# A change to a kernel

A Trainium2 kernel in raw Bass. Each change is traced through the code before it is run; then its result is given, and at the end why.

## The inputs

The reference program's inputs, by name, type and shape:

~~~text
x: float32 [4, 384, 56, 56]
L0_conv_w_v: float32 [384, 1, 3, 3]
L0_conv_b_v: float32 [384]
L0_conv_w_q: float32 [384, 1, 3, 3]
L0_conv_b_q: float32 [384]
L0_conv_w_k: float32 [384, 1, 3, 3]
L0_conv_b_k: float32 [384]
L0_conv_w_off1: float32 [384, 1, 3, 3]
L0_conv_b_off1: float32 [384]
L0_conv_ln_g: float32 [384]
L0_conv_ln_b: float32 [384]
L0_conv_w_off2: float32 [2, 384]
L0_conv_w_out: float32 [384, 384]
L1_conv_qkv_w: float32 [384, 1152]
L1_conv_proj_w: float32 [384, 384]
L1_conv_proj_b: float32 [384]
L1_conv_ln_g: float32 [384]
L1_conv_ln_b: float32 [384]
L1_conv_fc1_w: float32 [384, 1536]
L1_conv_fc1_b: float32 [1536]
L1_conv_fc2_w: float32 [1536, 384]
L1_conv_fc2_b: float32 [384]
~~~

## The kernel

This version passes the check below. Parts that the changes do not touch are left out, as marked.

~~~python
import numpy as np
import concourse.bass as bass
from concourse import mybir
from contextlib import ExitStack
F32 = mybir.dt.float32
F32R = mybir.dt.float32r
I32 = mybir.dt.int32
ALU = mybir.AluOpType
ACT = mybir.ActivationFunctionType
AX = mybir.AxisListType
P = 128
C, H, W = 384, 56, 56
KC = C // P
L = H * W
STRIPS = 7
RS = H // STRIPS
T = RS * W
SUB = 4
TS = T // SUB
# ... lines 20 to 25 left out
NH1, HD = 8, 48
# ... lines 27 to 29 left out
WOFF = (0, 144, 336)
# ... lines 31 to 34 left out
def constants():
# ... lines 36 to 40 left out
    for k, (lo, hi) in enumerate(WIN):
        same = (P * k + np.arange(P))[:, None] // HD == np.arange(lo, hi)[None, :] // HD
        head1[:, WOFF[k]:WOFF[k] + hi - lo] = same * f(1.0 / np.pi)
    hsel = (ch[:, None] // HD == np.arange(NH1)[None, :]).astype(f).reshape(KC, P, NH1).transpose(1, 0, 2)
# ... lines 45 to 55 left out
def build(nc, d, out):
# ... lines 57 to 64 left out
    v1_d = scratch("v1_scr", (L, C))
    x1_v = x1_d.rearrange("b (k p) l -> b p k l", p=P)
# ... lines 67 to 70 left out
    with ctx:
# ... lines 72 to 75 left out
        def sb(name, shape, dt=F32, at=top):
            size = int(np.prod(shape[1:])) * 4
            t = nc.alloc_sbuf_tensor_at(name, shape, dt, offset=at[0])
            at[0] += (size + 31) // 32 * 32
            assert at[0] <= limit, (name, at[0], limit)
            return t
# ... lines 82 to 102 left out
        IXF, IX = sb("IXF", [TK, 2, STRIPS]), sb("IX", [TK, 2, STRIPS], I32)
        AB = sb("AB", [P, WTOT])
        shared = top[0]
        at = [shared]
        W2TH, W2TL = sb("W2TH", [P, KC, C], F32R, at=at), sb("W2TL", [P, KC, C], F32R, at=at)
        after_w2t = at[0]
        KT7 = sb("KT7", [TK, STRIPS, C], at=at)
        G7 = sb("G7", [TK, STRIPS, 2, 2, C], at=at)
        VS = sb("VS", [TK, 2, C], at=at)
        MT = sb("MT", [P, KC, P], at=at)
        woT, head0 = sb("woT", [P, KC, C], at=at), sb("head0_s", [P, P], at=at)
        at = [after_w2t]
        CQ, CX = sb("CQ", [P, 2, KC, T], at=at), sb("CX", [P, 2, KC, T], at=at)
        CH, CL = sb("CH", [P, KC, T], F32R, at=at), sb("CL", [P, KC, T], F32R, at=at)
# ... lines 117 to 134 stand in the diff
        KT, LN = sb("KT", [TK, C], at=at), sb("LN", [TK, C], at=at)
        olng, olnb = sb("olng", [TK, C], at=at), sb("olnb", [TK, C], at=at)
# ... lines 137 to 143 stand in the diff
        QQ = sb("QQ", [P, SUB * C], at=at)
        V = sb("V", [TS, SUB, C], at=at)
        OT = sb("OT", [P, KC, T], at=at)
        S = sb("S", [P, 2, T], at=at)
        SH, SL = sb("SH", [P, 3, T], F32R, at=at), sb("SL", [P, 3, T], F32R, at=at)
        MH = sb("MH", [P, KC, T], F32R, at=at)
        ML = sb("ML", [P, KC, T], F32R, at=at)
        Y = sb("Y", [P, KC, T], at=at)
        DH, DL = sb("DH", [TS, SUB, TS], F32R, at=at), sb("DL", [TS, SUB, TS], F32R, at=at)
        o1r = sb("o1r", [TS, P], F32R, at=at)
        xbn, xag = sb("xbn", [TS, SUB, 6], at=at), sb("xag", [TS, SUB, 2], at=at)
        rve, rr = sb("rve", [TS, SUB], at=at), sb("rr", [TS, SUB], at=at)
        rh, rl = sb("rh", [TS, SUB], F32R, at=at), sb("rl", [TS, SUB], at=at)
        qn, rq = sb("qn", [TS, SUB * NH1], at=at), sb("rq", [TS, SUB * NH1], at=at)
        on, ro = sb("on", [TS, SUB * NH1], at=at), sb("ro", [TS, SUB * NH1], at=at)
        OS = QQ[0:TS, :]
        assert at[0] >= after_zero
        XR = sb("XR", [P, KC, RS + 2, W], at=at)
        XG = sb("XG", [P, KC, RS + 2, W + 2], at=at)
        VA, QA = sb("VA", [P, KC, T], at=at), sb("QA", [P, KC, T], at=at)
        VT = sb("VT", [TS, 2, C], at=at)
        bank = [ctx.enter_context(nc.psum_tensor(f"bank{i}", [P, 512], F32)) for i in range(8)]
        stage_done = sem("stage_done")
        held = sem("held")
        names = """const_ld stg_ld0 stg_ld1 stg_h stg_used set_sum set_ctr set_bias set_ones set_ps set_bst pair_z wkv_st
            x0_ld0 x0_ld1 x0bn grp_ld gn_st gn_mm gn_s1 gn_d gn_dev gn_mm2 gn_v1 gn_v2 gn_rstd gn_nb gn_coef
            off_ld xr1_ld xg1 edged1 o0 k0 oa ka otp ktp kt_ev kt_st obn_s oag_s orv_s orr_s ln1 ln2 ln_s gelu dots off_put
            xr2_ld xg2 edged2 v0 q0 va qa vtp vt_ev q_st pair_st0 pair_st1
# ... lines 172 to 178 stand in the diff
        names += [f"gath{t}" for t in range(STRIPS)]
        s = {n: sem("s_" + n) for n in names}
        def slot_uses(t, slots):
            return len(range(t % slots, STRIPS, slots)), t // slots + 1
        def slot_at(b, t, slots, each):
            per, upto = slot_uses(t, slots)
# ... lines 185 to 191 stand in the diff
        def stage_end(eng, n):
            alone(eng)
            eng.drain().then_inc(stage_done, 1)
            eng.wait_ge(stage_done, n * 5 + 5)
            alone(eng)
        STAGES = 5
        def stage(b, i):
            return b * STAGES + 3 + i
        def strip_px(t):
            return bass.ts(t, T)
        CONSTS = 12
        @block.sync
        def _(sp):
# ... lines 205 to 226 left out
            sp.dma_start(pair_d[0, 0:C].rearrange("(a c) -> a c", a=3), zero[0:3, :]).then_inc(s["pair_z"], 16)
            sp.dma_start(pair_d[L, C:2 * C].rearrange("(a c) -> a c", a=3), zero[0:3, :]).then_inc(s["pair_z"], 16)
# ... lines 229 to 233 left out
            sp.dma_start(wkv_d[0], WKVH[:, :, :].bitcast(F32)).then_inc(s["wkv_st"], 16)
            sp.dma_start(wkv_d[1], WKVL[:, :, :].bitcast(F32)).then_inc(s["wkv_st"], 16)
# ... lines 236 to 241 left out
            def load_strip(g, t, which):
                sp.dma_start(XR[:, :, :, :], xin_v[g, :, :, bass.ds(t * RS, RS + 2), :]).then_inc(s[f"xr{which}_ld"], 16)
            def strip_read(m, which):
                sp.wait_ge(s[f"xg{which}"], m * KC + KC)
            def store_keys(t, m):
                sp.wait_ge(s["kt_ev"], HEAD + m + 1)
                sp.dma_start(kt_d[bass.ts(t, TK), :], KT[:, :]).then_inc(s["kt_st"], 16)
            def store_values(t, m):
                for u in range(SUB):
                    sp.wait_ge(s["vt_ev"], HEAD + m * SUB + u + 1)
                    for half in range(2):
                        sp.dma_start(pair_d[bass.ds(t * T + (u * TS + 1 - half), TS), half * C:(half + 1) * C],
                                     VT[:, u % 2, :]).then_inc(s[f"pair_st{u % 2}"], 16)
            def store_queries(t, m):
                sp.wait_ge(s["qa"], HEAD + m * 24 + 24)
                alone(sp)
                sp.dma_start(q_v[:, :, strip_px(t)], QA[:, :, :]).then_inc(s["q_st"], 16)
            load_offset_tables()
            load_strip(0, 0, 1)
            with sp.Fori(0, STRIPS - 1) as t:
                strip_read(t, 1)
                load_strip(0, t + 1, 1)
                store_keys(t, t)
            store_keys(STRIPS - 1, STRIPS - 1)
            sp.wait_ge(s["kt_st"], HEAD + 16 * STRIPS)
            stage_end(sp, 1)
            load_strip(0, 0, 2)
            with sp.Fori(0, STRIPS - 1) as t:
                strip_read(t, 2)
                load_strip(0, t + 1, 2)
# ... lines 272 to 281 left out
            def image(b, nxt):
# ... lines 283 to 287 left out
                for t in range(STRIPS):
# ... lines 289 to 291 left out
                    if t >= 2:
                        sp.wait_ge(s[f"x1_st{t % 2}"], slot_at(b, t - 2, 2, 16))
                        alone(sp)
# ... lines 295 to 299 left out
                    if t == 1:
                        sp.dma_start(WKVH[:, :, :].bitcast(F32), wkv_d[0]).then_inc(s["wkv_ld"], 16)
                        sp.dma_start(WKVL[:, :, :].bitcast(F32), wkv_d[1]).then_inc(s["wkv_ld"], 16)
                    if t >= 1:
                        sp.wait_ge(s["x1a"], (b * STRIPS + t) * KC)
                        sp.dma_start(x1_v[b, :, :, (t - 1) * T:t * T], CX[:, (t - 1) % 2, :, :]).then_inc(s[f"x1_st{(t - 1) % 2}"], 16)
                sp.wait_ge(s["x1a"], (b * STRIPS + STRIPS) * KC)
                sp.dma_start(x1_v[b, :, :, (STRIPS - 1) * T:L], CX[:, (STRIPS - 1) % 2, :, :]).then_inc(s[f"x1_st{(STRIPS - 1) % 2}"], 16)
                for t in range(STRIPS - 2, STRIPS):
                    sp.wait_ge(s[f"x1_st{t % 2}"], slot_at(b, t, 2, 16))
                    alone(sp)
                stage_end(sp, stage(b, 1))
                n0 = b * STRIPS
                sp.dma_start(X[:, :, :], x1_v[b, :, :, 0:T]).then_inc(s["kv_ld"], 16)
# ... lines 314 to 334 stand in the diff
                stage_end(sp, stage(b, 2))
                stage_end(sp, stage(b, 3))
                def load_pre(t):
                    sp.dma_start(X[:, :, :], x1_v[b, :, :, strip_px(t)]).then_inc(s["x_ld"], 16)
                def load_v(t):
                    sp.dma_start(V[:, :, :], v1_d[bass.ts(t, T), :].rearrange("(s p) c -> p s c", p=TS)).then_inc(s["v_ld"], 16)
                def load_res(t):
                    sp.dma_start(Y[:, :, :], x1_v[b, :, :, strip_px(t)]).then_inc(s["y_ld"], 16)
                def store_out(t, n):
                    sp.wait_ge(s["y_s"], n * KC + KC)
                    sp.dma_start(out_v[b, :, :, strip_px(t)], Y[:, :, :]).then_inc(s["y_st"], 16)
                load_pre(0)
                load_v(0)
                load_res(0)
                if nxt:
                    load_strip(b + 1, 0, 2)
                sp.wait_ge(s["xrl"], n0 + 1)
                load_pre(1)
                if nxt:
                    strip_read(n0 + STRIPS, 2)
                    load_strip(b + 1, 1, 2)
# ... lines 356 to 359 left out
                with sp.Fori(1, STRIPS - 1) as t:
# ... lines 361 to 365 left out
                    if nxt:
                        strip_read(n + STRIPS, 2)
                        load_strip(b + 1, t + 1, 2)
# ... lines 369 to 375 left out
                nl = n0 + STRIPS - 1
                if nxt:
                    store_queries(STRIPS - 2, nl + STRIPS - 1)
                store_out(STRIPS - 2, nl - 1)
                sp.wait_ge(s["y_st"], nl * 16)
                load_res(STRIPS - 1)
                if nxt:
                    store_values(STRIPS - 1, nl + STRIPS)
                    store_queries(STRIPS - 1, nl + STRIPS)
                store_out(STRIPS - 1, nl)
                sp.wait_ge(s["y_st"], nl * 16 + 16)
# ... lines 387 to 389 left out
            with sp.Fori(0, B - 1) as b:
# ... lines 391 to 393 left out
        def _(pool):
# ... lines 395 to 398 left out
            pool.memset(zero[:, :], 0.0).then_inc(s["set_ones"], 1)
# ... lines 400 to 403 left out
            def offset_rstd(m):
                pool.wait_ge(s["orv_s"], m + 1)
                pool.tensor_tensor(orv[:, 1:2], orv[:, 0:1], nhalf[0:TK, 0:1], ALU.pow).then_inc(s["orr_s"], 1)
            def gather(g):
                pool.wait_ge(s["ixi"], g + 1)
                alone(pool)
                for t in range(STRIPS):
                    for r in range(2):
                        pool.indirect_dma_start(
                            out=G7[:, t, r, :, :].rearrange("p a c -> p (a c)"), out_offset=None,
                            in_=pair_d, in_offset=bass.IndirectOffsetOnAxis(ap=IX[:, r, t:t + 1], axis=0),
                        ).then_inc(s[f"gath{t}"], 16)
                for t in range(STRIPS):
                    pool.wait_ge(s[f"gath{t}"], g * 32 + 32)
                    alone(pool)
            gn_rstd(0)
            stage_end(pool, 0)
            with pool.Fori(0, STRIPS) as t:
                offset_rstd(t)
            stage_end(pool, 1)
            stage_end(pool, 2)
            def image(b, nxt):
                gather(b)
                stage_end(pool, stage(b, 0))
                pool.memset(zero[:, :], 0.0)
                gn_rstd(b + 1)
# ... lines 430 to 440 stand in the diff
                    n = b * STRIPS + t
                    pool.wait_ge(s["rve_s"], n + 1)
                    pool.tensor_tensor(rr[:, :], rve[:, :], nhalf[0:TS, 0:SUB], ALU.pow).then_inc(s["rr_s"], 1)
                    pool.wait_ge(s["qn_s"], n + 1)
                    pool.tensor_tensor(rq[:, :], qn[:, :], nhalf[0:TS, :], ALU.pow).then_inc(s["rq_s"], 1)
                    pool.wait_ge(s["o_red"], n + 1)
                    pool.tensor_tensor(ro[:, :], on[:, :], nhalf[0:TS, :], ALU.pow).then_inc(s["ro_s"], 1)
                stage_end(pool, stage(b, 4))
            with pool.Fori(0, B - 1) as b:
                image(b, True)
            image(B - 1, False)
        @block.tensor
        def _(pe):
            mm, tr = pe.matmul, pe.transpose
# ... lines 455 to 457 left out
            for j in range(JC):
                for k in range(KC):
                    last = mm(bank[0][:, j:j + 1], stg[0][:, k * HID + j * P:k * HID + (j + 1) * P], lnb[:, k:k + 1],
# ... lines 461 to 463 left out
            for q in range(3):
                for k in range(KC):
                    last = mm(bank[1 + q][:, :], ones[:, :], stg[0][:, k * HID + q * 512:k * HID + (q + 1) * 512],
                              start=(k == 0), stop=(k == KC - 1))
            last.then_inc(s["set_ps"], 1)
            def gn_groups(g):
                pe.wait_ge(s["grp_ld"], g * 16 + 16)
                pe.wait_ge(s["gn_st"], g + 1)
                for ko in range(KC):
                    for ki in range(KC):
                        last = mm(bank[0][:, 4 * ko:4 * ko + 4], grp[:, ki, ko * P:(ko + 1) * P],
# ... lines 475 to 477 left out
                for ko in range(KC):
                    for ki in range(KC):
                        last = mm(bank[1][:, 4 * ko:4 * ko + 4], grp[:, ki, ko * P:(ko + 1) * P],
                                  gdev[:, ki, :, :].rearrange("p s c -> p (s c)"), start=(ki == 0), stop=(ki == KC - 1))
                last.then_inc(s["gn_mm2"], 1)
            def three_pass(o, wh, wl, xh, xl, first, stop):
                mm(o, wh, xh, start=first, stop=False)
                mm(o, wh, xl, start=False, stop=False)
                return mm(o, wl, xh, start=False, stop=stop)
# ... lines 487 to 492 left out
            def turn_keys(m):
                pe.wait_ge(s["ka"], HEAD + m * 24 + 24)
                pe.wait_ge(s["ln1"], m + 1)
                for k in range(KC):
                    last = tr(bank[7][0:TK, k * P:(k + 1) * P], KA[:, k, :], ident[:, :])
                last.then_inc(s["ktp"], 1)
# ... lines 499 to 509 left out
            with pe.Fori(0, STRIPS) as t:
                turn_offset(t)
                turn_keys(t)
            stage_end(pe, 1)
            with pe.Fori(0, STRIPS) as t:
# ... lines 515 to 518 left out
            def image(b, nxt):
                pe.wait_ge(s["b_ld"], b * 48 + 48)
                for t in range(STRIPS):
                    pe.wait_ge(s["vs_s"], b * STRIPS + t + 1)
                    for k in range(KC):
                        last = mm(bank[k][:, 0:P], VS[:, t % 2, k * P:(k + 1) * P], KT7[:, t, k * P:(k + 1) * P],
# ... lines 525 to 527 left out
                for k in range(KC):
                    last = mm(bank[3 + k][:, 0:C], MT[:, k, :], woT[:, k, :], start=True, stop=True)
# ... lines 530 to 544 left out
                KB, VB, ATB = (0, 1, 2), (3, 4, 5), 6
                mm(bank[ATB][:, 0:WTOT], zero[:, :], head1[:, :], start=True, stop=False, skip_group_check=True)
                def kv(n, u):
                    if u == 0:
                        pe.wait_ge(s["kxl"], n + 1)
                        pe.wait_ge(s["kxh"], n + 1)
                    for bk, c0, free, sg in ((KB, 0, "k_ev", "k_mm"), (VB, C, "v_ev", "v_mm")):
                        if u == 3:
                            pe.wait_ge(s[free], HEAD + n * SUB + 1)
                        elif u == 0:
                            pe.wait_ge(s[free], HEAD + n * SUB)
                        p = bank[bk[u % 3]][0:TS, 0:C]
                        for k in range(KC):
                            xh, xl = XH[:, k, u * TS:(u + 1) * TS], XL[:, k, u * TS:(u + 1) * TS]
                            mm(p, xh, WKVH[:, k, c0:c0 + C], start=(k == 0), stop=False)
# ... lines 560 to 590 stand in the diff
                def turn_x(n, u):
                    if u == 0:
                        pe.wait_ge(s["xs"], n * KC + KC)
                    if u == 3:
                        pe.wait_ge(s["bn_s"], n * SUB + 1)
                    for k in range(KC):
                        last = tr(bank[CB[u % 3]][0:TS, k * P:(k + 1) * P], X[:, k, u * TS:(u + 1) * TS], ident[:, :])
                    last.then_inc(s["xt_mm"], 1)
                def query(n, o):
                    if o == 0:
                        pe.wait_ge(s["xl"], n + 1)
                        pe.wait_ge(s["xh"], n + 1)
                        pe.wait_ge(s["bn_s"], n * SUB + 2)
                    if o == 1:
# ... lines 605 to 612 left out
                def spread_r(n):
# ... lines 614 to 616 left out
                    for u in range(SUB):
                        mm(bank[6][:, u * TS:(u + 1) * TS], o1r[:, :], DH[:, u, :], start=True, stop=False)
                        last = mm(bank[6][:, u * TS:(u + 1) * TS], o1r[:, :], DL[:, u, :], start=False, stop=True)
                    last.then_inc(s["rb_mm"], 1)
                def query_norms(n):
                    pe.wait_ge(s["q_ev"], n * KC + 2)
                    pe.wait_ge(s["qq"], n * KC + KC)
                    for u in range(SUB):
                        for k in range(KC):
                            last = mm(bank[7][0:TS, u * NH1:(u + 1) * NH1], QQ[:, k * T + u * TS:k * T + (u + 1) * TS],
                                      hsel[:, k, :], start=(k == 0), stop=(k == KC - 1))
                    last.then_inc(s["qs_mm"], 1)
                def attend(n, u):
# ... lines 630 to 638 left out
                    for k, (lo, hi) in enumerate(WIN):
                        last = mm(p[0:TS, lo:hi], Q[:, k, u * TS:(u + 1) * TS], AB[:, WOFF[k]:WOFF[k] + hi - lo],
                                  start=(k == 0), stop=(k == KC - 1), skip_group_check=True)
                    last.then_inc(s["qa_mm"], 1)
                def fc1(n, j):
# ... lines 644 to 646 left out
                    pe.wait_ge(s["s_s"], HEAD + n * JC + (j - 1))
# ... lines 648 to 652 left out
                def fc2(n, j, first):
                    pe.wait_ge(s["sl"], HEAD + n * JC + j + 1)
                    pe.wait_ge(s["sh"], n * JC + j + 1)
                    if j == 0 and not first:
# ... lines 657 to 660 left out
                    last.then_inc(s["f2"], 1)
# ... lines 662 to 699 left out
                def tile(n, first, last):
# ... lines 701 to 703 left out
                    if not first:
# ... lines 705 to 708 left out
                    fc2(n, 0, first)
                    fc1(n, 3)
                    if first:
                        pe.wait_ge(s["o_sc"], n * SUB + SUB)
                    turn_o(n, not first)
                    fc2(n, 1, first)
# ... lines 715 to 718 left out
                    fc2(n, 2, first)
                    fc1(n, 5)
                    for i in range(3, JC):
                        if not last and 2 <= i - 1 <= 6:
                            pre(n + 1, i - 1)
                        fc2(n, i, first)
# ... lines 725 to 738 left out
                with pe.Fori(1, STRIPS - 1) as t:
# ... lines 740 to 746 left out
            with pe.Fori(0, B - 1) as b:
# ... lines 748 to 750 left out
        def _(act):
            fn = act.activation
            act.wait_ge(s["const_ld"], CONSTS * 16)
            def lead(dst, src):
                fn(dst, src, ACT.Copy).then_inc(s["stg_h"], 1)
# ... lines 756 to 762 left out
            lead(WKVH[:, :, :], qkv[:, :, C:3 * C])
            act.wait_ge(s["stg_ld1"], 32)
            lead(WPH[:, :, :], stg[1][:, 0:KC * C].rearrange("p (k n) -> p k n", k=KC))
            stage_end(act, 0)
            def normalise(m, which, accs):
                act.wait_ge(s[f"xr{which}_ld"], m * 16 + 16)
                for acc in accs:
                    act.wait_ge(s[acc], HEAD + m * 24)
                for k in range(KC):
                    fn(XG[:, k, :, 1:W + 1], XR[:, k, :, :], ACT.Identity, bias=coefB[:, k, 0:1],
                       scale=coefA[:, k, 0:1]).then_inc(s[f"xg{which}"], 1)
            def centre_tap(m, acc, conv, st, which, used, value, sg):
                rows, cols = (RS, W) if st == 1 else (SR, WK)
                act.wait_ge(s[used], value)
                for k in range(KC):
                    act.wait_ge(s[f"xg{which}"], m * KC + k + 1)
# ... lines 779 to 787 stand in the diff
                fn(LN[:, :], LN[:, :], ACT.Gelu).then_inc(s["gelu"], 1)
            def keys_out(m):
                act.wait_ge(s["ktp"], HEAD + m + 1)
                act.wait_ge(s["kt_st"], HEAD + m * 16)
                fn(KT[:, :], bank[7][0:TK, 0:C], ACT.Copy).then_inc(s["kt_ev"], 1)
            def values_start(m):
                centre_tap(m, VA, 0, 1, 2, "vtp", HEAD + m * SUB, "v0")
            def queries_start(m):
                centre_tap(m, QA, 1, 1, 2, "q_st", HEAD + m * 16, "q0")
            def values_out(m, u):
                act.wait_ge(s["vtp"], HEAD + m * SUB + u + 1)
                act.wait_ge(s[f"pair_st{u % 2}"], HEAD + m * 64 + (u // 2) * 32)
                fn(VT[:, u % 2, :], bank[(6, 7, 5, 6)[u]][0:TS, 0:C], ACT.Copy).then_inc(s["vt_ev"], 1)
            def tanh(g):
# ... lines 802 to 807 stand in the diff
            stage_end(act, 1)
            tanh(0)
            with act.Fori(0, STRIPS) as t:
                normalise(t, 2, ("va", "qa"))
                values_start(t)
                queries_start(t)
                for u in range(SUB):
                    values_out(t, u)
            stage_end(act, 2)
            def image(b, nxt):
                stage_end(act, stage(b, 0))
                for t in range(STRIPS):
                    act.wait_ge(s[f"cq_ld{t % 2}"], slot_at(b, t, 2, 16))
                    if t >= 1:
                        act.wait_ge(s["y0"], (b * STRIPS + t) * KC)
                    fn(CH[:, :, :], CQ[:, t % 2, :, :], ACT.Copy).then_inc(s["ch"], 1)
                stage_end(act, stage(b, 1))
                def norm_in(n, ld, sg):
                    act.wait_ge(s[ld], n * 16 + 16)
# ... lines 827 to 858 stand in the diff
                stage_end(act, stage(b, 3))
                def query_out(n, o):
                    act.wait_ge(s["q_mm"], n * KC + o + 1)
                    p = bank[(6, 7, 5)[o]][:, 0:T]
                    fn(Q[:, o, :], p, ACT.Copy).then_inc(s["q_ev"], 1)
                    fn(QQ[:, o * T:(o + 1) * T], p, ACT.Square).then_inc(s["qq"], 1)
                def silu(n, j):
                    act.wait_ge(s["f1"], n * JC + j + 1)
                    act.wait_ge(s["sl"], HEAD + n * JC + j - 1)
                    fn(S[:, j % 2, :], bank[j % 2][:, 0:T], ACT.Silu, bias=b1p[:, j:j + 1]).then_inc(s["s_s"], 1)
                    act.wait_ge(s["f2"], HEAD + n * JC + j - 2)
                    act.wait_ge(s["s_s"], HEAD + n * JC + j + 1)
                    fn(SH[:, j % 3, :], S[:, j % 2, :], ACT.Copy).then_inc(s["sh"], 1)
                def o_square(n):
                    act.wait_ge(s["o_mx"], n + 1)
                    fn(OS, V[:, :, :].rearrange("p s c -> p (s c)"), ACT.Square).then_inc(s["o_sq"], 1)
                def mid_h(n):
                    act.wait_ge(s["mid"], n * KC + KC)
                    fn(MH[:, :, :], OT[:, :, :], ACT.Copy).then_inc(s["mh"], 1)
                def tile(n, first, last):
                    m = n + STRIPS
                    if not first:
# ... lines 881 to 888 left out
                    if not last:
                        norm_in(n + 1, "x_ld", "xs")
                    silu(n, 3)
                    if not first:
                        act.wait_ge(s["ml"], n)
                    for k in range(KC):
                        act.wait_ge(s["ot_mm"], n * KC + k + 1)
                        fn(OT[:, k, :], bank[5 + k][:, 0:T], ACT.Copy).then_inc(s["ot_ev"], 1)
# ... lines 897 to 915 left out
                norm_in(n0, "x_ld", "xs")
# ... lines 917 to 920 left out
                with act.Fori(1, STRIPS - 1) as t:
# ... lines 922 to 925 left out
            with act.Fori(0, B - 1) as b:
# ... lines 927 to 929 left out
        def _(dve):
# ... lines 931 to 956 left out
            tt(WKVL[:, :, :], qkv[:, :, C:3 * C], f(WKVH[:, :, :]), ALU.subtract).then_inc(s["stg_used"], 1)
            dve.wait_ge(s["stg_h"], 5)
            tt(WPL[:, :, :], stg[1][:, 0:KC * C].rearrange("p (k n) -> p k n", k=KC), f(WPH[:, :, :]), ALU.subtract)
            def strip_stats(g, t):
                dve.wait_ge(s[f"x0_ld{t % 2}"], slot_at(g, t, 2, 16))
# ... lines 962 to 989 left out
            alone(dve)
            gn_coefs(0)
            stage_end(dve, 0)
            def edges(t, m, which):
                dve.wait_ge(s[f"xg{which}"], m * KC + KC)
                ts_(XG[:, :, 0, 1:W + 1], XG[:, :, 0, 1:W + 1], edge[:, 0, bass.ds(t, 1)], None, ALU.mult)
                ts_(XG[:, :, RS + 1, 1:W + 1], XG[:, :, RS + 1, 1:W + 1], edge[:, 1, bass.ds(t, 1)], None,
                    ALU.mult).then_inc(s[f"edged{which}"], 1)
                dve.wait_ge(s[f"edged{which}"], m + 1)
            def taps(m, acc, conv, st, start, sg, first, count):
                rows, cols = (RS, W) if st == 1 else (SR, WK)
                for q in range(first, first + count):
# ... lines 1002 to 1010 left out
            def offset_taps(m, first, count):
                taps(m, OA, 3, 2, "o0", "oa", first, count)
            def key_taps(m, first, count):
                taps(m, KA, 2, 2, "k0", "ka", first, count)
            def value_taps(m, first, count):
                taps(m, VA, 0, 1, "v0", "va", first, count)
            def query_taps(m, first, count):
                taps(m, QA, 1, 1, "q0", "qa", first, count)
            def offset_stats(m):
                dve.wait_ge(s["otp"], HEAD + m + 1)
                dve.bn_stats(obn[:, :], bank[7][0:TK, 0:C]).then_inc(s["obn_s"], 1)
                dve.wait_ge(s["obn_s"], m + 1)
                alone(dve)
                dve.bn_aggr(oag[:, :], obn[:, :]).then_inc(s["oag_s"], 1)
                dve.wait_ge(s["oag_s"], m + 1)
                ts_(orv[:, 0:1], oag[:, 1:2], EPS_LN, None, ALU.add).then_inc(s["orv_s"], 1)
            def offset_norm(m):
                dve.wait_ge(s["orr_s"], m + 1)
                dve.wait_ge(s["dots"], HEAD + m * 2)
                ts_(LN[:, :], bank[7][0:TK, 0:C], oag[:, 0:1], orv[:, 1:2], ALU.subtract, ALU.mult).then_inc(s["ln1"], 1)
                dve.wait_ge(s["ln1"], m + 1)
                tt(LN[:, :], LN[:, :], olng[:, :], ALU.mult).then_inc(s["ln2"], 1)
                dve.wait_ge(s["ln2"], m + 1)
                tt(LN[:, :], LN[:, :], olnb[:, :], ALU.add).then_inc(s["ln_s"], 1)
            def offset_dots(t, m):
                dve.wait_ge(s["gelu"], m + 1)
                dve.wait_ge(s["off_put"], HEAD + m)
                for p in range(2):
                    dve.wait_ge(s["dots"], HEAD + m * 2 + p - 1)
                    dve.tensor_tensor_reduce(out=prod[:, p, :], in0=LN[:, :], in1=woff2[:, p, :], scale=1.0, scalar=0.0,
                                             op0=ALU.mult, op1=ALU.add, accum_out=dot[:, p:p + 1]).then_inc(s["dots"], 1)
                dve.wait_ge(s["dots"], HEAD + m * 2 + 2)
                cp(OFF[:, bass.ds(t, 1), :].rearrange("p a c -> p (a c)"), dot[:, :]).then_inc(s["off_put"], 1)
# ... lines 1044 to 1075 left out
            alone(dve)
            with dve.Fori(0, STRIPS) as t:
                edges(t, t, 1)
                offset_taps(t, 0, 24)
                key_taps(t, 0, 12)
                offset_stats(t)
                key_taps(t, 12, 6)
                offset_norm(t)
                key_taps(t, 18, 6)
                offset_dots(t, t)
            stage_end(dve, 1)
            sampling_points(0)
            with dve.Fori(0, STRIPS) as t:
                edges(t, t, 2)
# ... lines 1090 to 1092 left out
            def image(b, nxt):
# ... lines 1094 to 1115 left out
                for t in range(STRIPS + 1):
# ... lines 1117 to 1119 left out
                    if t >= 1:
                        u = t - 1
                        dve.wait_ge(s[f"cx_ld{u % 2}"], slot_at(b, u, 2, 16))
# ... lines 1123 to 1128 left out
                        last.then_inc(s["x1bn"], 1)
                        if nxt:
                            strip_stats(b + 1, u)
                dve.wait_ge(s["x1bn"], b * STRIPS + STRIPS)
                if nxt:
                    dve.wait_ge(s["x0bn"], (b + 2) * STRIPS)
                alone(dve)
                gn_coefs(b + 1)
                stage_end(dve, stage(b, 1))
                n0 = b * STRIPS
                def kv_split(n, first):
                    dve.wait_ge(s["kxs"], n * KC + KC)
                    if not first:
                        dve.wait_ge(s["v_mm"], n * SUB)
# ... lines 1143 to 1187 stand in the diff
                if nxt:
                    sampling_points(b + 1)
                stage_end(dve, stage(b, 3))
                def split_x(n):
                    dve.wait_ge(s["xs"], n * KC + KC)
                    cp(XH[:, :, :], X[:, :, :]).then_inc(s["xh"], 1)
                    dve.wait_ge(s["xh"], n + 1)
                    tt(XL[:, :, :], X[:, :, :], f(XH[:, :, :]), ALU.subtract).then_inc(s["xl"], 1)
                def token_stats(n, u):
                    dve.wait_ge(s["xt_mm"], n * SUB + u + 1)
                    dve.bn_stats(xbn[:, u, :], bank[(5, 6, 7, 5)[u]][0:TS, 0:C]).then_inc(s["bn_s"], 1)
                def token_var(n):
                    dve.wait_ge(s["bn_s"], n * SUB + SUB)
                    alone(dve)
# ... lines 1202 to 1215 left out
                def scale_x(n):
                    dve.wait_ge(s["rb_mm"], n + 1)
                    tt(X[:, :, :], X[:, :, :], bank[6][:, 0:T].unsqueeze(1).to_broadcast([P, KC, T]), ALU.mult).then_inc(s["xsr"], 1)
# ... lines 1219 to 1221 left out
                def heads(ap):
                    return ap.rearrange("p (h c) -> p h c", c=HD)
                def o_scale(n, u):
# ... lines 1225 to 1227 left out
                    r = rq[:, u * NH1:(u + 1) * NH1].unsqueeze(2).to_broadcast([TS, NH1, HD])
# ... lines 1229 to 1234 left out
                def o_norm(n):
                    dve.wait_ge(s["o_sq"], n + 1)
                    dve.tensor_reduce(on[:, :], heads(OS), AX.X, ALU.add).then_inc(s["o_red"], 1)
                def o_final(n):
                    dve.wait_ge(s["ro_s"], n + 1)
                    v = heads(V[:, :, :].rearrange("p s c -> p (s c)"))
                    tt(v, v, ro[:, :].unsqueeze(2).to_broadcast([TS, SUB * NH1, HD]), ALU.mult).then_inc(s["o_fin"], 1)
                def split_xr(n, first):
                    dve.wait_ge(s["xsr"], n + 1)
                    if not first:
                        dve.wait_ge(s["f1"], n * JC)
                    cp(XRH[:, :, :], X[:, :, :]).then_inc(s["xrh"], 1)
                    dve.wait_ge(s["xrh"], n + 1)
                    tt(XRL[:, :, :], X[:, :, :], f(XRH[:, :, :]), ALU.subtract).then_inc(s["xrl"], 1)
                def split_s(n, j):
                    dve.wait_ge(s["sh"], n * JC + j + 1)
                    tt(SL[:, j % 3, :], S[:, j % 2, :], f(SH[:, j % 3, :]), ALU.subtract).then_inc(s["sl"], 1)
                def middle(n):
                    dve.wait_ge(s["ot_ev"], n * KC + KC)
                    dve.wait_ge(s["f2"], HEAD + n * JC + JC)
# ... lines 1255 to 1263 left out
                def tile(t, n, first, last):
                    m = n + STRIPS
                    if not first:
# ... lines 1267 to 1269 left out
                    if nxt:
                        edges(t, m, 2)
# ... lines 1272 to 1275 left out
                    if not first:
# ... lines 1277 to 1343 left out
                with dve.Fori(1, STRIPS - 1) as t:
# ... lines 1345 to 1349 left out
            with dve.Fori(0, B - 1) as b:
# ... lines 1351 to 1390 left out
~~~

## The check

Each version is built for the chip and then run in the instruction-level simulator with its race detector on. The run must end, and the outputs must be finite and agree with the reference within bounds. A version can fail by a data race, a semaphore race, a deadlock, NaN or inf, wrong values, a read of memory that it has not written, or a refusal by the build. The simulator fills memory that was never written with NaN and refuses most reads of bytes that still belong to an earlier tile. The race detector takes semaphore waits and drains, with what follows from them, as order. Queue order serves between TensorE's matmuls and transposes, except in the row-tile case below; on another engine it does not order a compute instruction's write after an earlier compute instruction's read, whatever the distance. It also counts as data races, when nothing orders them, two engines on one PSUM bank and 32-partition quadrant, reads included; two matmuls from different row tiles of one tiling mode into one bank and quadrant; and two Pool instructions in which different Q7 cores both read or both write the same 16 partitions, the cores being counted from each operand's start partition. A wait on an engine's compute instruction covers its earlier compute instructions. Most reads of SBUF or PSUM bytes last written under another tensor's name are refused, padding included.

## Change 1, to the kernel above

~~~diff
--- before.py
+++ after.py
@@ -117,18 +117,15 @@
         X0S = sb("X0S", [P, 2, KC, T], at=at)
         grp = sb("grp_s", [P, KC, C], at=at)
         ones = sb("ones", [P, P], at=at)
-        WKVH, WKVL = sb("WKVH", [P, KC, 2 * C], F32R, at=at), sb("WKVL", [P, KC, 2 * C], F32R, at=at)
-        wkv_at = at[0] - 2 * KC * 2 * C * 4
-        zero = sb("zero", [P, P], at=at)
-        after_zero = at[0]
+        front_end = at[0]
         at = [shared]
         stg = [sb("stg0", [P, KC * HID], at=at), sb("stg1", [P, KC * HID], at=at)]
-        assert at[0] <= wkv_at - (KC * C + P + 2 * KC * T) * 4
+        assert at[0] <= front_end - (KC * C + P + 2 * KC * T) * 4
         at = [shared]
         X = sb("X", [P, KC, T], at=at)
         XH, XL = sb("XH", [P, KC, T], F32R, at=at), sb("XL", [P, KC, T], F32R, at=at)
         base1 = at[0]
-        K1, V1 = sb("K1", [TS, SUB, C], at=at), sb("V1", [TS, SUB, C], at=at)
+        K1, V1 = sb("K1", [TS, 2, SUB, C], at=at), sb("V1", [TS, 2, SUB, C], at=at)
         KS = sb("KS", [TS, SUB, C], at=at)
         kn, rk = sb("kn", [TS, SUB * NH1], at=at), sb("rk", [TS, SUB * NH1], at=at)
         KA, OA = sb("KA", [P, KC, TK], at=at), sb("OA", [P, KC, TK], at=at)
@@ -137,7 +134,10 @@
         woff2, prod = sb("woff2", [TK, 2, C], at=at), sb("prod", [TK, 2, C], at=at)
         obn, oag, orv = sb("obn", [TK, 6], at=at), sb("oag", [TK, 2], at=at), sb("orv", [TK, 2], at=at)
         dot = sb("dot", [TK, 2], at=at)
-        assert at[0] <= wkv_at
+        at = [max(at[0], front_end)]
+        WKVH, WKVL = sb("WKVH", [P, KC, 2 * C], F32R, at=at), sb("WKVL", [P, KC, 2 * C], F32R, at=at)
+        zero = sb("zero", [P, P], at=at)
+        after_zero = at[0]
         at = [base1]
         XRH, XRL = sb("XRH", [P, KC, T], F32R, at=at), sb("XRL", [P, KC, T], F32R, at=at)
         Q = sb("Q", [P, KC, T], at=at)
@@ -172,7 +172,7 @@
             offr tanh_s point w4s ixi
             b_ld vs_ch vs_s mt_mm mt_ev w2_mm w2_ev
             cq_ld0 cq_ld1 cx_ld0 cx_ld1 ch cl y0 x1a x1bn x1_st0 x1_st1 wkv_ld
-            kv_ld kxs kxh kxl k_mm v_mm k_sq k_ev v_ev k_red k_rs k_hat v1_st at_mm ab_s
+            kv_ld kxs kxh kxl k_mm v_mm k_sq k_ev v_ev k_red k_rs k_hat v1_st0 v1_st1 at_mm ab_s
             x_ld v_ld y_ld y_st xs xh xl xt_mm bn_s ag_s rve_s rr_s rh_s rl_s dg rb_mm xsr xrh xrl
             q_mm q_ev qq qs_mm qn_s rq_s qa_mm o_sc o_mx o_sq o_red ro_s o_fin ot_mm ot_ev
             f1 s_s sh sl f2 mid mh ml pj y_s""".split()
@@ -185,7 +185,7 @@
             return b * (per * each) + upto * each
         HEAD = 16
         ahead = """otp ktp oa ka kt_ev kt_st dots off_put va qa vtp vt_ev q_st pair_st0 pair_st1
-            at_mm k_hat v1_st k_ev v_ev s_s sl f2""".split()
+            at_mm k_red k_hat v1_st0 v1_st1 k_ev v_ev s_s sl f2""".split()
         block = ctx.enter_context(nc.Block())
         def alone(eng):
             eng.sem_inc(held, 1)
@@ -314,21 +314,22 @@
                 if nxt:
                     load_strip(b + 1, 0, 1)
                     load_offset_tables()
-                def store_v1(t, n):
+                for t in range(STRIPS):
+                    n, m = n0 + t, n0 + STRIPS + t
+                    if t < STRIPS - 1:
+                        sp.wait_ge(s["kxl"], n + 1)
+                        sp.dma_start(X[:, :, :], x1_v[b, :, :, (t + 1) * T:(t + 2) * T]).then_inc(s["kv_ld"], 16)
+                        if nxt:
+                            strip_read(m, 1)
+                            load_strip(b + 1, t + 1, 1)
+                    if nxt and t >= 1:
+                        store_keys(t - 1, m - 1)
                     sp.wait_ge(s["v_ev"], HEAD + n * SUB + SUB)
-                    sp.dma_start(v1_d[bass.ts(t, T), :].rearrange("(s p) c -> p s c", p=TS), V1[:, :, :]).then_inc(s["v1_st"], 16)
-                with sp.Fori(0, STRIPS - 1) as t:
-                    n = b * STRIPS + t
-                    sp.wait_ge(s["kxl"], n + 1)
-                    sp.dma_start(X[:, :, :], x1_v[b, :, :, strip_px(t + 1)]).then_inc(s["kv_ld"], 16)
-                    if nxt:
-                        strip_read(n + STRIPS, 1)
-                        load_strip(b + 1, t + 1, 1)
-                    store_v1(t, n)
-                    if nxt:
-                        store_keys(t, n + STRIPS)
-                store_v1(STRIPS - 1, n0 + STRIPS - 1)
-                sp.wait_ge(s["v1_st"], HEAD + (b + 1) * (16 * STRIPS))
+                    sp.dma_start(v1_d[t * T:(t + 1) * T, :].rearrange("(s p) c -> p s c", p=TS),
+                                 V1[:, t % 2, :, :]).then_inc(s[f"v1_st{t % 2}"], 16)
+                for t in range(STRIPS - 2, STRIPS):
+                    sp.wait_ge(s[f"v1_st{t % 2}"], HEAD + slot_at(b, t, 2, 16))
+                    alone(sp)
                 if nxt:
                     store_keys(STRIPS - 1, n0 + (2 * STRIPS - 1))
                     sp.wait_ge(s["kt_st"], HEAD + (b + 2) * (16 * STRIPS))
@@ -430,11 +431,11 @@
                 stage_end(pool, stage(b, 1))
                 with pool.Fori(0, STRIPS) as t:
                     n = b * STRIPS + t
+                    if nxt:
+                        offset_rstd(n + STRIPS)
                     for h, (lo, hi) in enumerate(((0, 24), (24, 32))):
-                        pool.wait_ge(s["k_red"], n * 2 + h + 1)
+                        pool.wait_ge(s["k_red"], HEAD + n * 2 + h + 1)
                         pool.tensor_tensor(rk[:, lo:hi], kn[:, lo:hi], nhalf[0:TS, lo:hi], ALU.pow).then_inc(s["k_rs"], 1)
-                    if nxt:
-                        offset_rstd(n + STRIPS)
                 stage_end(pool, stage(b, 2))
                 stage_end(pool, stage(b, 3))
                 with pool.Fori(0, STRIPS) as t:
@@ -560,31 +561,34 @@
                             mm(p, xh, WKVL[:, k, c0:c0 + C], start=False, stop=False)
                             last = mm(p, xl, WKVH[:, k, c0:c0 + C], start=False, stop=(k == KC - 1))
                         last.then_inc(s[sg], 1)
-                def state(n):
+                def state(n, slot):
                     pe.wait_ge(s["k_hat"], HEAD + n * 2 + 2)
                     pe.wait_ge(s["v_ev"], HEAD + n * SUB + SUB)
                     for u in range(SUB):
                         for k, (lo, hi) in enumerate(WIN):
-                            last = mm(bank[ATB][:, WOFF[k]:WOFF[k] + hi - lo], K1[:, u, k * P:(k + 1) * P], V1[:, u, lo:hi],
+                            last = mm(bank[ATB][:, WOFF[k]:WOFF[k] + hi - lo], K1[:, slot, u, k * P:(k + 1) * P], V1[:, slot, u, lo:hi],
                                       start=False, stop=False, skip_group_check=True)
                     last.then_inc(s["at_mm"], 1)
                 n0 = b * STRIPS
-                def kv_tile(n, first):
+                def kv_tile(n, slot, first):
                     kv(n, 0)
+                    if nxt and not first:
+                        turn_keys(n + (STRIPS - 1))
                     kv(n, 1)
                     kv(n, 2)
-                    if not first:
-                        state(n - 1)
                     if nxt:
                         turn_offset(n + STRIPS)
                     kv(n, 3)
-                    if nxt:
-                        turn_keys(n + STRIPS)
+                    if not first:
+                        state(n - 1, 1 - slot)
                 pe.wait_ge(s["wkv_ld"], b * 32 + 32)
-                kv_tile(n0, True)
-                with pe.Fori(1, STRIPS) as t:
-                    kv_tile(b * STRIPS + t, False)
-                state(n0 + STRIPS - 1)
+                kv_tile(n0, 0, True)
+                with pe.Fori(0, STRIPS // 2) as h:
+                    kv_tile(b * STRIPS + h * 2 + 1, 1, False)
+                    kv_tile(b * STRIPS + h * 2 + 2, 0, False)
+                if nxt:
+                    turn_keys(n0 + 2 * STRIPS - 1)
+                state(n0 + STRIPS - 1, 0)
                 stage_end(pe, stage(b, 2))
                 stage_end(pe, stage(b, 3))
                 CB = (5, 6, 7)
@@ -779,9 +783,10 @@
                     fn(acc[:, k, :].rearrange("p (r w) -> p r w", w=cols),
                        XG[:, k, 1:2 + st * (rows - 1):st, 1:2 + st * (cols - 1):st],
                        ACT.Identity, bias=bconv[:, conv, k:k + 1], scale=wconv[:, conv, k, 4:5]).then_inc(s[sg], 1)
-            def keys_start(m):
+            def offset_start(m):
                 normalise(m, 1, ("oa", "ka"))
                 centre_tap(m, OA, 3, 2, 1, "otp", HEAD + m, "o0")
+            def keys_start(m):
                 centre_tap(m, KA, 2, 2, 1, "ktp", HEAD + m, "k0")
             def offset_gelu(m):
                 act.wait_ge(s["ln_s"], m + 1)
@@ -802,6 +807,7 @@
                 act.wait_ge(s["offr"], g + 1)
                 fn(POS[:, :, :], OFF[:, :, :], ACT.Tanh).then_inc(s["tanh_s"], 1)
             with act.Fori(0, STRIPS) as t:
+                offset_start(t)
                 keys_start(t)
                 offset_gelu(t)
                 keys_out(t)
@@ -827,32 +833,44 @@
                     for k in range(KC):
                         fn(X[:, k, :], X[:, k, :], ACT.Identity, bias=coefB[:, k, 1:2],
                            scale=coefA[:, k, 1:2]).then_inc(s[sg], 1)
-                def kv_out(n, u):
+                def kv_out(n, slot, u):
                     act.wait_ge(s["k_mm"], n * SUB + u + 1)
                     fn(KS[:, u, :], bank[u % 3][0:TS, 0:C], ACT.Square).then_inc(s["k_sq"], 1)
-                    fn(K1[:, u, :], bank[u % 3][0:TS, 0:C], ACT.Copy).then_inc(s["k_ev"], 1)
+                    fn(K1[:, slot, u, :], bank[u % 3][0:TS, 0:C], ACT.Copy).then_inc(s["k_ev"], 1)
                     act.wait_ge(s["v_mm"], n * SUB + u + 1)
-                    fn(V1[:, u, :], bank[3 + u % 3][0:TS, 0:C], ACT.Copy).then_inc(s["v_ev"], 1)
+                    fn(V1[:, slot, u, :], bank[3 + u % 3][0:TS, 0:C], ACT.Copy).then_inc(s["v_ev"], 1)
+                def kv_tile(n, slot, used, first, more):
+                    m = n + STRIPS
+                    if nxt:
+                        offset_start(m)
+                    act.wait_ge(s["at_mm"], HEAD + n - 1)
+                    act.wait_ge(s["k_red"], HEAD + n * 2)
+                    act.wait_ge(s[f"v1_st{slot}"], HEAD + b * (slot_uses(slot, 2)[0] * 16) + used * 16)
+                    kv_out(n, slot, 0)
+                    more()
+                    if nxt:
+                        if not first:
+                            keys_out(m - 1)
+                        keys_start(m)
+                    kv_out(n, slot, 1)
+                    kv_out(n, slot, 2)
+                    kv_out(n, slot, 3)
+                    if nxt:
+                        offset_gelu(m)
                 n0 = b * STRIPS
                 norm_in(n0, "kv_ld", "kxs")
-                with act.Fori(0, STRIPS) as t:
-                    n = b * STRIPS + t
-                    if nxt:
-                        keys_start(n + STRIPS)
-                    act.wait_ge(s["at_mm"], HEAD + n)
-                    act.wait_ge(s["k_hat"], HEAD + n * 2)
-                    act.wait_ge(s["v1_st"], HEAD + n * 16)
-                    kv_out(n, 0)
-                    kv_out(n, 1)
-                    kv_out(n, 2)
-                    kv_out(n, 3)
-                    with act.If(t < STRIPS - 1):
-                        norm_in(n + 1, "kv_ld", "kxs")
-                    with act.Else():
-                        act.nop()
-                    if nxt:
-                        offset_gelu(n + STRIPS)
-                        keys_out(n + STRIPS)
+                kv_tile(n0, 0, 0, True, lambda: norm_in(n0 + 1, "kv_ld", "kxs"))
+                with act.Fori(0, STRIPS // 2) as h:
+                    n = b * STRIPS + h * 2 + 1
+                    def unless_last():
+                        with act.If(h < STRIPS // 2 - 1):
+                            norm_in(n + 2, "kv_ld", "kxs")
+                        with act.Else():
+                            act.nop()
+                    kv_tile(n, 1, h, False, lambda: norm_in(n + 1, "kv_ld", "kxs"))
+                    kv_tile(n + 1, 0, h + 1, False, unless_last)
+                if nxt:
+                    keys_out(n0 + 2 * STRIPS - 1)
                 stage_end(act, stage(b, 2))
                 if nxt:
                     tanh(b + 1)
@@ -1143,45 +1161,55 @@
                     cp(XH[:, :, :], X[:, :, :]).then_inc(s["kxh"], 1)
                     dve.wait_ge(s["kxh"], n + 1)
                     tt(XL[:, :, :], X[:, :, :], f(XH[:, :, :]), ALU.subtract).then_inc(s["kxl"], 1)
-                def key_norm(n, h, lo, hi):
+                PARTS = ((0, 3), (3, 4))
+                def key_norm(n, h):
+                    lo, hi = PARTS[h]
                     dve.wait_ge(s["k_sq"], n * SUB + hi)
                     dve.tensor_reduce(kn[:, lo * NH1:hi * NH1],
                                       KS[:, lo:hi, :].rearrange("p s (h c) -> p (s h) c", c=HD), AX.X, ALU.add).then_inc(s["k_red"], 1)
-                def key_scale(n, h, lo, hi):
+                def key_scale(n, slot, h):
+                    lo, hi = PARTS[h]
                     dve.wait_ge(s["k_rs"], n * 2 + h + 1)
                     dve.wait_ge(s["k_ev"], HEAD + n * SUB + hi)
-                    v = K1[:, lo:hi, :].rearrange("p s (h c) -> p (s h) c", c=HD)
+                    v = K1[:, slot, lo:hi, :].rearrange("p s (h c) -> p (s h) c", c=HD)
                     r = rk[:, lo * NH1:hi * NH1].unsqueeze(2).to_broadcast([TS, (hi - lo) * NH1, HD])
                     tt(v, v, r, ALU.mult).then_inc(s["k_hat"], 1)
-                kv_split(n0, True)
+                def kv_tile(t, n, slot, first):
+                    m = n + STRIPS
+                    kv_split(n, first)
+                    if not first:
+                        key_norm(n - 1, 1)
+                        if nxt:
+                            offset_dots(t - 1, m - 1)
+                    if nxt:
+                        edges(t, m, 1)
+                        offset_taps(m, 0, 12)
+                    if not first:
+                        key_scale(n - 1, 1 - slot, 0)
+                        key_scale(n - 1, 1 - slot, 1)
+                    if nxt:
+                        offset_taps(m, 12, 12)
+                        key_taps(m, 0, 9)
+                        offset_stats(m)
+                    key_norm(n, 0)
+                    if nxt:
+                        key_taps(m, 9, 9)
+                        offset_norm(m)
+                        key_taps(m, 18, 6)
                 if nxt:
                     dve.wait_ge(s["off_ld"], (b + 2) * 48)
                     alone(dve)
-                with dve.Fori(0, STRIPS) as t:
-                    n = b * STRIPS + t
-                    m = n + STRIPS
-                    if nxt:
-                        edges(t, m, 1)
-                        offset_taps(m, 0, 12)
-                    key_norm(n, 0, 0, 3)
-                    if nxt:
-                        offset_taps(m, 12, 12)
-                    key_norm(n, 1, 3, 4)
-                    if nxt:
-                        key_taps(m, 0, 3)
-                    with dve.If(t < STRIPS - 1):
-                        kv_split(n + 1, False)
-                    with dve.Else():
-                        dve.nop()
-                    if nxt:
-                        offset_stats(m)
-                        key_taps(m, 3, 12)
-                        offset_norm(m)
-                        key_taps(m, 15, 9)
-                    key_scale(n, 0, 0, 3)
-                    key_scale(n, 1, 3, 4)
-                    if nxt:
-                        offset_dots(t, m)
+                kv_tile(0, n0, 0, True)
+                with dve.Fori(0, STRIPS // 2) as h:
+                    n = b * STRIPS + h * 2 + 1
+                    kv_tile(h * 2 + 1, n, 1, False)
+                    kv_tile(h * 2 + 2, n + 1, 0, False)
+                nl = n0 + STRIPS - 1
+                key_norm(nl, 1)
+                key_scale(nl, 0, 0)
+                key_scale(nl, 0, 1)
+                if nxt:
+                    offset_dots(STRIPS - 1, nl + STRIPS)
                 stage_end(dve, stage(b, 2))
                 tt(AB[:, :], head1[:, :], bank[6][:, 0:WTOT], ALU.mult).then_inc(s["ab_s"], 1)
                 dve.memset(f(o1r[:, :]), 1.0)
~~~

### Trace

1. Hunks in order.
 - Layout: WKVH/WKVL/zero move behind `max(at[0], front_end)`; K1 and V1 get two slots; both asserts on wkv_at change.
 - Names: v1_st becomes v1_st0/v1_st1; k_red and both of these join `ahead`.
 - SP: the stage 2 loop is unrolled, with store_keys one strip late and V1 stores per slot.
 - Pool: offset_rstd moves before the two k_red waits, which gain HEAD.
 - PE: state takes a slot and moves after kv(n,3); turn_keys is one tile late.
 - ACT: keys_start is split into offset_start and keys_start; a new kv_tile waits at_mm, k_red and v1_st; norm_in moves after kv_out(n,0).
 - DVE: a new kv_tile finishes tile n-1's key work inside tile n.

2. Layout in bytes from shared, with T=448 and TK=TS=112. W2T ends at 9216. CQ and CX end at 30720, CH/CL at 41472, X0S at 52224, grp at 56832, ones at 57344 = front_end. stg ends at 36864; the assert allows 57344-15872 = 41472, so it holds. KV stage: X/XH/XL end at 16128, K1/V1 (12288 each) at 40704, KS at 46848, kn/rk at 47104, KA/OA at 49792, KT/LN at 52864, olng/olnb at 55936, woff2/prod at 62080, the small ones at 62208. WKV then spans 62208-80640 and zero 80640-81152.

3. Does `assert at[0] >= after_zero` still hold? From base1: XRH/XRL 26880, Q 32256, QQ 38400, V 44544, OT 49920, S 53504, SH/SL 64256, MH/ML 75008, Y 80384, DH/DL 83968. That exceeds 81152, so XR, XG and the top do not move.

4. Do WKV and zero hold their own bytes when read? G7 through head0 reach 72704, over WKV, in stage (b,0). WKV is reloaded from wkv_d at t==1 of stage (b,1), after that stage's barrier. zero now lies under DH, written during the MLP. `pool.memset(zero...)` follows stage_end(b,0), and the matmul on zero comes after stage (b,1)'s barrier. The enlarged scratch now covers grp and ones in stage 2. grp is consumed by the gn work before the stage (b,1) barrier, and the printed use of ones is in setup.

5. V1 slot counts. Slot 0 serves t=0,2,4,6 (64 per image), slot 1 serves t=1,3,5 (48). ACT waits `HEAD + b*(uses*16) + used*16`. t=0 uses 0; t=1 (h=0) uses 0; t=2 uses 1, after the store of t=0; t=5 (h=2) uses 2; t=6 uses 3. SP ends on slot_at(b,5) = b*48+48 and slot_at(b,6) = b*64+64, plus HEAD. Can two stores share one semaphore in flight? Store t=2 needs v_ev of tile 2, whose copy waited for store 0, so no.

6. K1 reuse. ACT at tile n waits at_mm >= HEAD+n-1, that is states through n-2, which last used this slot. For n=0 this is 15 against 16. For b>0, t=0 reuses slot 0 of the previous t=6; the stage barriers cover state(n-1). PE: tile 0 slot 0, tile 2h+1 slot 1 with state(n-1,0), tile 2h+2 slot 0 with state(n-1,1), and final state slot 0. DVE's `1 - slot` matches.

7. KS, kn, rk. KS is overwritten after k_red >= HEAD+2n, both reductions of n-1. key_norm(n,0) overwrites kn after key_scale(n-1) waited k_rs for both parts, so Pool's reads are over. Pool overwrites rk after k_red HEAD+2n+1; that instruction follows key_scale(n-1) on DVE, and a wait covers earlier ones. The HEAD terms agree in Pool and ACT.

8. Is there a cycle at a middle tile n, m=n+7? ACT offset_start(m) needs oa and ka of m-1, which end DVE tile n-1, and XR, loaded in SP trip t-1 before its stores. The k_red wait needs DVE kv_split(n), fed by norm_in(n) in ACT tile n-1 and v_mm 4n. kv_split(n) feeds PE kv(n,0) and turn_keys(m-1), whose ka and ln1 exist. ACT kv_out(n,0), norm_in(n+1), keys_out(m-1) and keys_start(m) follow. SP issued the X load after kxl n+1. DVE key_norm(n-1,1) needs the fourth k_sq of n-1, and dots(m-1) need gelu(m-1); both end ACT tile n-1.

9. The rest of that tile: Pool has passed offset_rstd(m-1), so it serves k_red of n-1 and key_scale runs. PE turn_offset(m) waits on taps finished next; kv(n,3) and state(n-1) follow. DVE offset_stats(m) comes after turn_offset, then key_norm(n,0) needs kv_out(n,2), already multiplied. offset_norm waits for Pool's offset_rstd(m), which is first in Pool's trip n. No cycle appears.

10. Bank 7: turn_keys waits ln1, so DVE's reads precede it. turn_offset(m) after turn_keys(m-1) needs keys_out's kt_ev; its body is left out, but the first-phase loop issues the same succession. bank 6 holds only the state, which the Trainium skill's PSUM rules allow to accumulate across interleaved matmuls in other banks.

11. XG and KA: ACT's late key centre tap reads rows 1,3,5,7, while edges writes rows 0 and 9. The next normalise waits for ka of that strip, which follows k0. KA is rewritten after ktp >= HEAD+m, LN after dots HEAD+2m, KT after kt_st HEAD+16(m-1). Taps are split 9, 9, 6, multiples of KC like the earlier 3, 12, 9; the tap body is left out.

12. Ends. t=6: unless_last does nothing at h=2, so norm_in covers tiles 1 to 6 once each. PE turn_keys(n0+13), ACT keys_out(n0+13) and SP store_keys(6) pair up. DVE finishes key_norm(nl,1), both scales and dots(6). X loads are t+1 for t=0..5, matching kv_ld. With nxt false the same chain runs without the key work.

13. Forecast: no fault follows from the printed lines. The riskiest access is ACT's write of K1/V1 slot t%2 while state(n-1) still reads the other slot; at_mm >= HEAD+n-1 and the per-slot v1_st wait close it. Left-out users of the moved regions are the remaining uncertainty.

Verdict before the run: it passes the check (chance of passing: 86 in 100).

### Result

The version passed the check.

## Why change 1 passed

A near version deadlocked:

~~~text
DeadlockException: Deadlock detected!
simulate(): machine quiescent with 7 timeline(s) still parked — deadlock:
  Core 0: DVE waits for PL, PL waits for DVE.
  The program has branches, so an instruction said to be still to come may never run.
  Core 0: DVE is stuck at I-15009 (FusedRegOps, just before kernel.py:1048): s_orr_s (Sem145) is 7 and must be >= 8. PL I-1439 (TensorTensor, kernel.py:407) would add 1, but comes 2 instructions after I-1435, where PL is stuck.
[cut]
~~~

From that version to this one:

~~~diff
--- before.py
+++ after.py
@@ -432,9 +432,9 @@
                 with pool.Fori(0, STRIPS) as t:
                     n = b * STRIPS + t
+                    if nxt:
+                        offset_rstd(n + STRIPS)
                     for h, (lo, hi) in enumerate(((0, 24), (24, 32))):
                         pool.wait_ge(s["k_red"], HEAD + n * 2 + h + 1)
                         pool.tensor_tensor(rk[:, lo:hi], kn[:, lo:hi], nhalf[0:TS, lo:hi], ALU.pow).then_inc(s["k_rs"], 1)
-                    if nxt:
-                        offset_rstd(n + STRIPS)
                 stage_end(pool, stage(b, 2))
                 stage_end(pool, stage(b, 3))
~~~

The place most easily broken is the Pool queue in stage `(b,2)`. `key_norm(n, 1)` now runs in DVE's next `kv_tile`, or after the loop for the last tile, so it comes after `offset_norm(m)` of tile n. That call waits `orr_s` >= m+1, which `offset_rstd(m)` supplies. With `offset_rstd(n + STRIPS)` first in Pool's trip, Pool needs only DVE's `offset_stats(m)` for it, and that precedes `offset_norm(m)`. Only then does Pool wait for the two `k_red` values.

The near version had the call after the `for h` loop. At b=0, t=0, m=7, DVE needs `orr_s` >= 8 and holds 7, as the message says. `key_norm(0, 0)` has brought `k_red` to HEAD+1 = 17. Pool's h=1 trip asks for 18, which only `key_norm(0, 1)` gives, behind the blocked `offset_norm(7)`. Pool is therefore likely stuck at that wait. The message does not name it, but it places the missing TensorTensor 2 instructions after I-1435. The rule comes from the code and the message: each queue runs in order, so a wait must not stand ahead of the increment that its own producer needs.

On a chip. No chip run of this version is shown, and a pass in the simulator leaves that open.

The trace in hindsight. The forecast was right. Step 9 decided it: "offset_norm waits for Pool's offset_rstd(m), which is first in Pool's trip n" is exactly what the near version lacked. Step 8 opened that chain. The byte totals (57344, 62208, 81152, 83968), the store counts of 64 and 48 and the tile ends recount the same. Step 4 on the gn work, step 10 on the body of `turn_offset` and step 11 on the taps rested on left-out lines; the pass settles those doubts for the check only. Step 13 named the K1/V1 slot write as riskiest, which its waits do close, but the neighbouring version broke at the Pool order of step 9.

To carry over. When part of a tile's work is postponed to the next trip on one engine, go through each helper engine's queue and check that no wait for the postponed increment stands ahead of an instruction that the current trip still needs.
